# A change to a kernel

A Trainium2 kernel in raw Bass. Each change is traced through the code before it is run; then its result is given, and at the end why.

## The inputs

From the reference program:

~~~python
kernel_name = 'mk_seq_postln_d1_jaxref_r4_68da40'
~~~

The reference program's inputs, by name, type and shape:

~~~text
L0_attn_x: float32 [8, 2048, 256]
L0_attn_q_w: float32 [256, 256]
L0_attn_q_b: float32 [256]
L0_attn_k_w: float32 [256, 256]
L0_attn_k_b: float32 [256]
L0_attn_v_w: float32 [256, 256]
L0_attn_v_b: float32 [256]
L0_attn_conv_w: float32 [256, 1, 3]
L0_attn_conv_b: float32 [256]
L0_attn_out_w: float32 [256, 256]
L0_attn_out_b: float32 [256]
L0_ffn_ln_gamma: float32 [256]
L0_ffn_ln_beta: float32 [256]
L0_ffn_fc1_q: int32 [256, 1024]
L0_ffn_fc1_scales: float32 [2, 1024]
L0_ffn_fc1_bias: float32 [1024]
L0_ffn_fc2_q: int32 [1024, 256]
L0_ffn_fc2_scales: float32 [8, 256]
L0_ffn_fc2_bias: float32 [256]
~~~

## The kernel

This version passes the check below. Parts that the changes do not touch are left out, as marked.

~~~python
from contextlib import ExitStack
import concourse.bass as bass
from concourse import mybir
F32 = mybir.dt.float32
F32R = mybir.dt.float32r
I32 = mybir.dt.int32
ALU = mybir.AluOpType
ACT = mybir.ActivationFunctionType
AX = mybir.AxisListType
P = 128
B, N, C = 8, 2048, 256
H, D = 16, 16
NK = N // 2
F = 1024
QB = 512
NB = B * N // QB
BPB = N // QB
CC = C // P
FC = F // P
TT = QB // P
KB = QB // 2
KT = NK // P
G = 4
HG = H // G
KMAX = 3 * D
VC = 2 * D
STEPS = G * KT
LEAD = 12
EPS = 1e-5
QB_C, KB_C, VB_C, CB_C, GA_C, BE_C, CW_C, B1_C = 0, 2, 4, 6, 8, 10, 12, 18
NCOLS = B1_C + FC
OB_R, B2_R, S1_R, S2_R = 0, C, 2 * C, 2 * C + CC * F
NROWS = S2_R + FC * C
def build_layer(nc, x, wq_t, wk_t, wv_t, wo_t, w1_q, w2_q, cols, rows, out):
    x_blk = x.rearrange("(n t p) c -> n p t c", t=TT, p=P)
    out_blk = out.rearrange("(n t p) c -> n p t c", t=TT, p=P)
    scratch = lambda name, shape: nc.dram_tensor(name, shape, F32, kind="Internal").ap()
    q_hi_d, q_lo_d = scratch("q_hi_d", [NB, C, QB]), scratch("q_lo_d", [NB, C, QB])
    k_hi_d, k_lo_d = scratch("k_hi_d", [B, C, NK]), scratch("k_lo_d", [B, C, NK])
    v_d = scratch("v_d", [B, NK, H * VC])
    num_d, den_d = scratch("num_d", [NB, C, QB]), scratch("den_d", [NB, C, QB])
    with ExitStack() as whole:
        keep = lambda name, shape, dt=F32: whole.enter_context(nc.sbuf_tensor(name, shape, dt))
        col = keep("col", [P, NCOLS])
        ident = keep("ident", [P, P])
        wo = keep("wo", [P, CC, C])
# ... lines 47 to 58 left out
def stage(nc):
    ctx = ExitStack()
    sb = lambda name, shape, dt=F32: ctx.enter_context(nc.sbuf_tensor(name, shape, dt))
    ps = lambda name, shape: ctx.enter_context(nc.psum_tensor(name, shape, F32))
    sem = lambda name: ctx.enter_context(nc.semaphore(name))
    return ctx, sb, ps, sem
def setup(nc, e):
    col, ident, wo, b1, b1_half, ob, b2_half = (e[k] for k in ("col", "ident", "wo", "b1", "b1_half", "ob", "b2_half"))
    w1_hi, w1_lo, w2_hi, w2_lo, qb_scaled, minus_half = (
        e[k] for k in ("w1_hi", "w1_lo", "w2_hi", "w2_lo", "qb_scaled", "minus_half"))
    ctx, sb, ps, sem = stage(nc)
    with ctx:
# ... lines 71 to 74 left out
        ones, half, quarter = sb("ones", [P, P]), sb("half", [1, P]), sb("quarter", [1, P])
# ... lines 76 to 85 left out
        NS = (CC * F + FC * C) // 512
# ... lines 87 to 89 left out
        def _(sp):
            for dst, src in loads:
                if len(src.shape) == 3:
                    src = src.rearrange("(a p) n -> p a n", p=P) if src.shape[0] != P else src
                elif src.shape[0] != dst.shape[0]:
                    src = src.rearrange("(a p) n -> p a n", p=P)
                sp.dma_start(dst, src).then_inc(loaded, 16)
            sp.wait_ge(loaded, all_loaded)
        @block.gpsimd
        def _(pool):
            pool.memset(ident[:, :], 0.0).then_inc(masked, 1)
            pool.memset(ones[:, :], 1.0).then_inc(consts, 1)
            pool.memset(half[:, :], 0.5).then_inc(consts, 1)
            pool.memset(quarter[:, :], 0.25).then_inc(consts, 1)
            pool.memset(minus_half[:, :], -0.5).then_inc(consts, 1)
            pool.wait_ge(masked, 1)
            pool.affine_select(out=ident[:, :], in_=ident[:, :], compare_op=ALU.not_equal, fill=1.0, base=0,
                               pattern=[[-1, P]], channel_multiplier=1).then_inc(masked, 1)
        @block.tensor
        def _(pe):
            pe.wait_ge(consts, 4)
            pe.wait_ge(loaded, all_loaded)
            for i in range(NS):
                if i >= 2:
                    pe.wait_ge(scale_used, i - 1)
                lhs = ones[0:1, :] if i < W1S else quarter[:, :]
                pe.matmul(scale_ps[i % 2][:, :], lhs, row[:, S1_R + 512 * i:S1_R + 512 * (i + 1)],
                          start=True, stop=True).then_inc(scale_up, 1)
            pe.wait_ge(vb_up, CC)
            for c in range(CC):
                pe.matmul(ob_ps[:, :], vb_wide[:, c, :], wo[:, c, :], start=c == 0, stop=False)
            pe.matmul(ob_ps[:, :], ones[0:1, :], row[:, OB_R:OB_R + C], start=False, stop=True).then_inc(bias_up, 1)
            pe.matmul(b2_ps[:, :], half[:, :], row[:, B2_R:B2_R + C], start=True, stop=True).then_inc(bias_up, 1)
            pe.wait_ge(w1_up, W1S)
            for f in range(FC):
                for c in range(CC):
                    last = pe.matmul(b1_ps[:, f:f + 1], w1_f[:, c, f * P:(f + 1) * P], col[:, BE_C + c:BE_C + c + 1],
                                     start=c == 0, stop=c == CC - 1)
            last.then_inc(bias_up, 1)
        @block.vector
        def _(dve):
            dve.wait_ge(consts, 4)
            dve.wait_ge(loaded, all_loaded)
            for c in range(CC):
                dve.tensor_scalar(vb_wide[:, c, :], ones[:, :], col[:, VB_C + c:VB_C + c + 1], None,
                                  ALU.mult).then_inc(vb_up, 1)
            dve.tensor_scalar(qb_scaled[:, :], col[:, QB_C:QB_C + CC], float(D) ** -0.5, None, ALU.mult)
            steps = 0
# ... lines 138 to 170 left out
def project(nc, e):
    x_blk, col, ident, wq, wk, wv, qb_scaled = (e[k] for k in ("x_blk", "col", "ident", "wq", "wk", "wv", "qb_scaled"))
    q_hi_d, q_lo_d, k_hi_d, k_lo_d, v_d = (e[k] for k in ("q_hi_d", "q_lo_d", "k_hi_d", "k_lo_d", "v_d"))
    ctx, sb, ps, sem = stage(nc)
    with ctx:
        two = range(2)
# ... lines 177 to 197 left out
        ST = 5 * 16
# ... lines 199 to 201 left out
            def load(m, j):
                sp.wait_ge(turned, CC * (m + 1))
                sp.wait_ge(begun, 1)
                sp.dma_start(x_in[j % 2][:, :, :], x_blk[m]).then_inc(x_loaded[j % 2], 16)
# ... lines 206 to 235 left out
        def _(pe):
            with pe.Fori(0, B) as b:
                for j in range(BPB):
# ... lines 239 to 247 left out
                    for h in range(CC):
                        pe.wait_ge(q_up, CC * m + h + 1)
                        for c in range(CC):
                            last = pe.matmul(q_ps[h][:, :], wq[:, c, h * P:(h + 1) * P], x_t[i][:, c, 1:QB + 1],
                                             start=c == 0, stop=c == CC - 1)
                        last.then_inc(q_mm, 1)
                    pe.wait_ge(conv_up, 1 + CC * m + CC)
                    pe.wait_ge(k_up, 1 + CC * m)
                    for h in range(CC):
                        for c in range(CC):
                            last = pe.matmul(k_ps[:, h, :], wk[:, c, h * P:(h + 1) * P], conv[i][:, c, :],
                                             start=c == 0, stop=c == CC - 1)
                    last.then_inc(k_mm, 1)
                    pe.wait_ge(v_up, 1 + m)
                    for t in range(KB // P):
                        for c in range(CC):
                            last = pe.matmul(v_ps[:, t, :], conv[i][:, c, t * P:(t + 1) * P], wv[:, c, :],
                                             start=c == 0, stop=c == CC - 1)
                    last.then_inc(v_mm, 1)
        @block.scalar
        def _(act):
            act.sem_inc(xt_up, CC)
            act.sem_inc(q_up, CC)
            act.wait_ge(ones_up, 2)
            with act.Fori(0, B) as b:
                for j in range(BPB):
                    m, i = BPB * b + j, j % 2
                    before = BPB * ST // 2 * b + ST * (j // 2)
                    act.wait_ge(q_mm, 1 + CC * m)
                    act.wait_ge(edge_up, 1 + m)
                    for c in range(CC):
                        act.wait_ge(turned, CC * m + c + 1 + 2 * CC)
                        nc.scalar.activation(x_t[i][:, c, 1:QB + 1], xt_ps[c][:, :], ACT.Copy).then_inc(xt_up, 1)
                    act.wait_ge(lo_up, 1 + 2 * m)
                    for h in range(CC):
                        act.wait_ge(q_mm, 1 + CC * m + h + 1)
                        nc.scalar.activation(q_f[i][:, h, :], q_ps[h][:, :], ACT.Identity,
                                             bias=qb_scaled[:, h:h + 1], scale=float(D) ** -0.5).then_inc(q_up, 1)
                    act.wait_ge(k_mm, m + 1)
                    for h in range(CC):
                        nc.scalar.activation(k_f[i][:, h, :], k_ps[:, h, :], ACT.Identity,
                                             bias=col[:, KB_C + h:KB_C + h + 1]).then_inc(k_up, 1)
                    act.wait_ge(stored[i], 1 + before)
                    act.wait_ge(v_mm, 1 + m + 1)
                    nc.scalar.activation(v_f[i][:, :, :, 0:D], v_ps[:, :, :].rearrange("p t (h d) -> p t h d", h=H),
                                         ACT.Copy).then_inc(v_up, 1)
        @block.vector
        def _(dve):
            with dve.Fori(0, B) as b:
                for j in range(BPB):
# ... lines 298 to 308 left out
                    for c in range(CC):
                        dve.tensor_scalar(acc[0][:, c, :], x_t[i][:, c, 0:QB:2], w(c, 0), col[:, CB_C + c:CB_C + c + 1],
                                          ALU.mult, ALU.add).then_inc(acc_up, 1)
                    for c in range(CC):
                        dve.wait_ge(acc_up, 2 * CC * m + c + 1)
                        dve.scalar_tensor_tensor(out=acc[1][:, c, :], in0=x_t[i][:, c, 1:QB:2], scalar=w(c, 1),
                                                 in1=acc[0][:, c, :], op0=ALU.mult, op1=ALU.add).then_inc(acc_up, 1)
                    for c in range(CC):
                        dve.wait_ge(acc_up, 2 * CC * m + CC + c + 1)
                        dve.scalar_tensor_tensor(out=conv[i][:, c, :], in0=x_t[i][:, c, 2:QB + 1:2], scalar=w(c, 2),
                                                 in1=acc[1][:, c, :], op0=ALU.mult, op1=ALU.add).then_inc(conv_up, 1)
                    dve.wait_ge(stored[i], 1 + before)
                    dve.wait_ge(q_up, CC * m + 2 * CC)
# ... lines 322 to 325 left out
        def _(pool):
            for i in two:
                pool.memset(v_f[i][:, :, :, :], 1.0).then_inc(ones_up, 1)
            with pool.Fori(0, B) as b:
                for j in range(BPB):
                    m, i = BPB * b + j, j % 2
                    pool.wait_ge(stored[i], 1 + BPB * ST // 2 * b + ST * (j // 2))
                    pool.wait_ge(hi_up, 2 * m + 1)
                    pool.tensor_tensor(q_lo[i][:, :, :], q_f[i][:, :, :], q_hi[i][:, :, :].bitcast(F32),
                                       ALU.subtract).then_inc(lo_up, 1)
                    pool.wait_ge(hi_up, 2 * m + 2)
                    pool.tensor_tensor(k_lo[i][:, :, :], k_f[i][:, :, :], k_hi[i][:, :, :].bitcast(F32),
                                       ALU.subtract).then_inc(lo_up, 1)
def attention(nc, e):
    q_hi_d, q_lo_d, k_hi_d, k_lo_d, v_d, num_d, den_d, ident = (
        e[k] for k in ("q_hi_d", "q_lo_d", "k_hi_d", "k_lo_d", "v_d", "num_d", "den_d", "ident"))
    ctx, sb, ps, sem = stage(nc)
    with ctx:
        two, groups = range(2), range(G)
        q_s = [sb(f"q_s{g}", [P, HG, QB], F32R) for g in groups]
        k_s = [sb(f"k_s{g}", [P, 2, NK], F32R) for g in groups]
        v_s = [sb(f"v_s{g}", [P, KT, HG, VC]) for g in groups]
        probs = [sb(f"probs{i}", [P, HG, QB]) for i in two]
        half_max = [sb(f"half_max{i}", [P, TT * HG, 2]) for i in two]
        neg_max = [sb(f"neg_max{i}", [P, TT * HG]) for i in two]
        max_row = [sb(f"max_row{i}", [HG, QB], F32R) for i in two]
        o_sb = [sb(f"o_sb{i}", [P, QB]) for i in two]
        score_ps = [ps(f"score_ps{i}", [P, 2, QB]) for i in two]
        first_ps = [ps(f"first_ps{i}", [P, 512]) for i in two]
        pv_ps, turn_ps = ps("pv_ps", [P, QB]), ps("turn_ps", [HG, QB])
        q_loaded = [sem(f"q_loaded{g}") for g in groups]
        kv_loaded = [sem(f"kv_loaded{g}") for g in groups]
        m_loaded = [sem(f"m_loaded{g}") for g in groups]
        o_stored = [sem(f"o_stored{i}") for i in two]
        first_mm, first_used, maxed, turned, row_up = (
            sem(n) for n in ("first_mm", "first_used", "maxed", "max_turned", "row_up"))
        scored, exped, pv_done, o_up, ones_up = (sem(n) for n in ("scored", "exped", "pv_done", "o_up", "k_ones_up"))
        begun = sem("sp_begun2")
        QL, KVL, ML, OS = 6 * 16, 7 * 16, 16, 2 * HG * 16
        half_rows = range(2)
        block = ctx.enter_context(nc.Block())
        @block.sync
        def _(sp):
            def load_q(n, g):
                for h in half_rows:
                    for r, src in enumerate((q_hi_d, q_hi_d, q_lo_d)):
                        heads = src[n][g * HG * D:(g + 1) * HG * D, :].rearrange("(a h d) t -> h d a t", h=2, d=D)
                        at = h * KMAX + r * D
                        sp.dma_start(q_s[g][at:at + D, h::2, :].bitcast(F32), heads[h]).then_inc(q_loaded[g], 16)
            def load_kv(b, g):
                for h in half_rows:
                    for r, src in enumerate((k_hi_d, k_lo_d, k_hi_d)):
                        heads = src[b][g * HG * D:(g + 1) * HG * D, :].rearrange("(a h d) t -> h d a t", h=2, d=D)
                        at = h * KMAX + r * D
                        sp.dma_start(k_s[g][at:at + D, :, :].bitcast(F32), heads[h]).then_inc(kv_loaded[g], 16)
                vs = v_d[b].rearrange("(t p) c -> p t c", p=P)[:, :, g * HG * VC:(g + 1) * HG * VC]
                sp.dma_start(v_s[g][:, :, :, :].rearrange("p t h c -> p t (h c)"), vs).then_inc(kv_loaded[g], 16)
            def load_max(n, g):
                sp.wait_ge(row_up, 1 + G * n + g + 1)
                sp.wait_ge(begun, 1)
                sp.dma_start(q_s[g][P - 1:P, :, :].bitcast(F32), max_row[g % 2][:, :].bitcast(F32))\
                    .then_inc(m_loaded[g], 16)
            def one_block(n, refill, next_kv):
                for g in groups:
                    if g + 1 < G:
                        load_max(n, g + 1)
                    elif refill:
                        load_max(n + 1, 0)
                    if refill:
                        if next_kv is None:
                            sp.wait_ge(scored, 2 * (STEPS * n + KT * (g + 1)))
                        else:
                            sp.wait_ge(pv_done, STEPS * n + KT * (g + 1) + 2)
                            sp.wait_ge(begun, 1)
                            load_kv(next_kv, g)
                            sp.wait_ge(kv_loaded[g], KVL * (next_kv + 1))
                        sp.wait_ge(begun, 1)
                        load_q(n + 1, g)
                    sp.wait_ge(o_up, 1 + G * n + g + 1)
                    sp.wait_ge(begun, 1)
                    for h in range(HG):
                        rows = slice((g * HG + h) * D, (g * HG + h + 1) * D)
                        o = o_sb[g % 2]
                        sp.dma_start(num_d[n][rows, :], o[h * VC:h * VC + D, :]).then_inc(o_stored[g % 2], 16)
                        sp.dma_start(den_d[n][rows, :], o[h * VC + D:(h + 1) * VC, :]).then_inc(o_stored[g % 2], 16)
            sp.sem_inc(begun, 1)
            for given in (*o_stored, *m_loaded, o_up, row_up):
                sp.sem_inc(given, 1)
# ... lines 414 to 416 left out
            for g in groups:
                sp.wait_ge(kv_loaded[g], KVL)
                load_q(0, g)
            load_max(0, 0)
# ... lines 421 to 425 left out
            for i in two:
                sp.wait_ge(o_stored[i], 1 + OS * NB * G // 2)
        @block.gpsimd
        def _(pool):
            for g in groups:
                pool.memset(q_s[g][:, :, :].bitcast(F32), 0.0).then_inc(ones_up, 1)
        @block.tensor
        def _(pe):
            def first(n, part, u):
                g, r = part // KT % G, part % KT
                n1 = n + part // STEPS
                if r == 0 and u == 0:
                    pe.wait_ge(q_loaded[g], QL * (n1 + 1))
                t, a, h, keys = r // 2, r % 2, u % 2, u // 2
                pe.wait_ge(first_used, 4 * (STEPS * n + part) + u + 1)
                pe.matmul(first_ps[u % 2][:, :], q_s[g][0:P - 1, 2 * a + h, t * P:(t + 1) * P],
                          k_s[g][0:P - 1, a, keys * 512:(keys + 1) * 512], start=True, stop=True)\
                    .then_inc(first_mm, 1)
            def turn_max(n, g):
                pe.wait_ge(row_up, 1 + G * n + g)
                pe.wait_ge(maxed, G * n + g + 1)
                for t in range(TT):
                    last = pe.transpose(turn_ps[:, t * P:(t + 1) * P], neg_max[g % 2][:, t * HG:(t + 1) * HG],
                                        ident[:, :])
                last.then_inc(turned, 1)
            def scores(n, s, a):
                n, s = (n + 1, 0) if s == STEPS else (n, s)
                g, t = s // KT, s % KT
                if t == 0 and a == 0:
                    pe.wait_ge(m_loaded[g], 1 + ML * (n + 1))
                pe.wait_ge(exped, 2 * (STEPS * n + s) + a + 1)
                for h in half_rows:
                    last = pe.matmul(score_ps[a][:, h, :], k_s[g][:, a, t * P:(t + 1) * P],
                                     q_s[g][:, 2 * a + h, :], start=True, stop=True)
                last.then_inc(scored, 1)
            def weigh(n, s):
                g, t = s // KT, s % KT
                if t == 0:
                    pe.wait_ge(o_up, 1 + G * n + g)
                pe.wait_ge(exped, 2 * (STEPS * n + s) + 4)
                for h in range(HG):
                    last = pe.matmul(pv_ps[h * VC:(h + 1) * VC, :], v_s[g][:, t, h, :], probs[s % 2][:, h, :],
                                     start=t == 0, stop=t == KT - 1)
                last.then_inc(pv_done, 1)
            def one_block(n, more):
                for s in range(STEPS):
                    ahead = more or s + LEAD < STEPS
                    follow = more or s + 1 < STEPS
                    if ahead:
                        first(n, s + LEAD, 0)
                    if follow:
                        scores(n, s + 1, 0)
                    if ahead:
                        first(n, s + LEAD, 1)
                    if follow:
                        scores(n, s + 1, 1)
                    if ahead:
                        first(n, s + LEAD, 2)
                    weigh(n, s)
                    if ahead:
                        first(n, s + LEAD, 3)
                    if s % KT == (2 * KT - LEAD) % KT:
                        g = s // KT + 1
                        if g < G:
                            turn_max(n, g)
                        elif more:
                            turn_max(n + 1, 0)
            pe.sem_inc(first_used, 2)
            pe.sem_inc(exped, 2)
            for part in range(LEAD):
                for u in range(4):
                    first(0, part, u)
                if part == KT:
                    turn_max(0, 0)
            scores(0, 0, 0)
            scores(0, 0, 1)
            with pe.Fori(0, NB - 1) as n:
# ... lines 503 to 505 left out
        def _(act):
            def exps(n, s):
                n, s = (n + 1, 0) if s == STEPS else (n, s)
                k = STEPS * n + s
                for a in range(2):
                    if a == 0:
                        act.wait_ge(pv_done, k + 1)
                    act.wait_ge(scored, 2 * k + a + 1)
                    nc.scalar.activation(probs[s % 2][:, 2 * a:2 * a + 2, :], score_ps[a][:, :, :], ACT.Exp)\
                        .then_inc(exped, 1)
            def one_block(n, more):
                for s in range(STEPS):
                    if more or s + 1 < STEPS:
                        exps(n, s + 1)
                    if s % KT == KT - 1:
                        g = s // KT
                        act.wait_ge(o_stored[g % 2], 1 + OS * 2 * n + OS * (g // 2))
                        act.wait_ge(pv_done, STEPS * n + s + 1 + 2)
                        nc.scalar.activation(o_sb[g % 2][:, :], pv_ps[:, :], ACT.Copy).then_inc(o_up, 1)
            act.sem_inc(pv_done, 2)
            exps(0, 0)
            with act.Fori(0, NB - 1) as n:
                one_block(n, True)
            one_block(NB - 1, False)
        @block.vector
        def _(dve):
            def maxima(n, part):
                g, r = part // KT % G, part % KT
                t, a = r // 2, r % 2
                for u in range(4):
                    h, keys = u % 2, u // 2
                    i = 4 * (STEPS * n + part) + u
                    dve.wait_ge(first_mm, i + 1)
                    c = t * HG + 2 * a + h
                    dve.reduce_max(half_max[g % 2][:, c, keys:keys + 1], first_ps[u % 2][:, :], AX.X)\
                        .then_inc(first_used, 1)
                if r == KT - 1:
                    k = (part + 1) // KT
                    dve.wait_ge(first_used, 4 * (STEPS * n + part + 1) + 2)
                    dve.tensor_reduce(neg_max[g % 2][:, :], half_max[g % 2][:, :, :], AX.X, ALU.max, negate=True)\
                        .then_inc(maxed, 1)
            def rows(n, g):
                back = G * n + g - 2
                slot, full = (g - 2, n + 1) if g >= 2 else (g + 2, n)
                dve.wait_ge(m_loaded[slot], 1 + ML * full)
                dve.wait_ge(turned, G * n + g + 1)
                dve.tensor_copy(max_row[g % 2][:, :], turn_ps[:, :]).then_inc(row_up, 1)
            def one_block(n, more):
                for s in range(STEPS):
                    if more or s + LEAD < STEPS:
                        maxima(n, s + LEAD)
                    if s % KT == (2 * KT - LEAD) % KT:
                        g = s // KT + 1
                        if g < G:
                            rows(n, g)
                        elif more:
                            rows(n + 1, 0)
            for g in groups:
                dve.memset(k_s[g][2 * KMAX:P, :, :].bitcast(F32), 1.0).then_inc(ones_up, 1)
            for part in range(LEAD):
                maxima(0, part)
                if part == KT:
                    rows(0, 0)
            with dve.Fori(0, NB - 1) as n:
                one_block(n, True)
            one_block(NB - 1, False)
def finish(nc, e):
    x_blk, out_blk, num_d, den_d, ident, wo = (e[k] for k in ("x_blk", "out_blk", "num_d", "den_d", "ident", "wo"))
    w1_hi, w1_lo, w2_hi, w2_lo, b1, b1_half, ob, b2_half, minus_half = (
        e[k] for k in ("w1_hi", "w1_lo", "w2_hi", "w2_lo", "b1", "b1_half", "ob", "b2_half", "minus_half"))
    ctx, sb, ps, sem = stage(nc)
    with ctx:
        two = range(2)
        RING = 4
        x_in = [sb(f"x_res{i}", [P, TT, C]) for i in two]
        num = [sb(f"num{i}", [P, CC, QB]) for i in two]
        den = [sb(f"den{i}", [P, CC, QB]) for i in two]
        rden = sb("rden", [P, CC, QB])
        attn = [sb(f"attn{i}", [P, CC, QB]) for i in two]
        x_ob = sb("x_ob", [P, TT, C])
        r1 = sb("r1", [P, TT, C])
# ... lines 587 to 602 left out
        fc2_ps = [ps(f"fc2_ps{i}", [P, 2, C]) for i in two]
        in_loaded = [sem(f"in_loaded{i}") for i in two]
        out_stored = [sem(f"out_stored{i}") for i in two]
        rden_up, attn_up, xob_up, proj_mm, r1_up = (sem(n) for n in ("rden_up", "attn_up", "xob_up", "proj_mm", "r1_up"))
        st = [sem(f"st{i}") for i in range(3)]
        pw = [sem(f"pw{i}") for i in range(3)]
        x1_up, x1b_up, hid_up, ht_mm, hhi_up, hlo_up = (
            sem(n) for n in ("x1_up", "x1b_up", "hid_up", "ht_mm", "hhi_up", "hlo_up"))
        fc1_mm, pre_up, act_up, ahi_up, alo_up, fc2_mm, r3_up, y_up = (
            sem(n) for n in ("fc1_mm", "pre_up", "act_up", "ahi_up", "alo_up", "fc2_mm", "r3_up", "y_up"))
        sp_begun = sem("sp_begun3")
        LD = 3 * 16
        SN = 2 * TT + 1
        block = ctx.enter_context(nc.Block())
        def loop(eng, body):
            with eng.Fori(0, NB // 2 - 1) as i:
                for j in two:
                    body(2 * i + j, i, j, True)
            body(NB - 2, NB // 2 - 1, 0, True)
            body(NB - 1, NB // 2 - 1, 1, False)
        def after(i, j):
            return (i, 1) if j == 0 else (i + 1, 0)
        @block.sync
        def _(sp):
            def load(n, j):
                by_row = lambda a: a.rearrange("(c p) n -> p c n", p=P)
                sp.dma_start(x_in[j][:, :, :], x_blk[n]).then_inc(in_loaded[j], 16)
                sp.dma_start(num[j][:, :, :], by_row(num_d[n])).then_inc(in_loaded[j], 16)
                sp.dma_start(den[j][:, :, :], by_row(den_d[n])).then_inc(in_loaded[j], 16)
            def store(n, j):
                sp.wait_ge(y_up, TT * n + TT)
                sp.wait_ge(sp_begun, 1)
                sp.dma_start(out_blk[n], y_out[j][:, :, :]).then_inc(out_stored[j], 16)
            sp.sem_inc(sp_begun, 1)
            for given in (fc1_mm, attn_up, ht_mm, *out_stored, hlo_up, r1_up, r3_up, proj_mm):
                sp.sem_inc(given, 1)
            for j in two:
                load(j, j)
            with sp.Fori(0, NB // 2 - 1) as i:
                for j in two:
                    n = 2 * i + j
                    sp.wait_ge(xob_up, n + 1)
                    sp.wait_ge(sp_begun, 1)
                    load(n + 2, j)
                    store(n, j)
            for j in two:
                store(NB - 2 + j, j)
            for j in two:
                sp.wait_ge(out_stored[j], 1 + 16 * NB // 2)
        @block.tensor
        def _(pe):
            def project_out(n, j):
                pe.wait_ge(attn_up, 1 + n + 1)
                for t in range(TT):
                    if t % 2 == 0:
                        pe.wait_ge(r1_up, 1 + 2 * n)
                    for c in range(CC):
                        last = pe.matmul(proj_ps[t // 2][:, t % 2, :], attn[j][:, c, t * P:(t + 1) * P], wo[:, c, :],
                                         start=c == 0, stop=c == CC - 1)
                    if t % 2:
                        last.then_inc(proj_mm, 1)
            def turn_hidden(n):
                pe.wait_ge(hid_up, TT * n + TT)
                pe.wait_ge(hlo_up, 1 + CC * n)
                for c in range(CC):
                    for t in range(TT):
                        last = pe.transpose(ht_ps[c][:, t * P:(t + 1) * P], hid[:, t, c * P:(c + 1) * P], ident[:, :])
                    last.then_inc(ht_mm, 1)
            def fc1(n):
                pe.wait_ge(hlo_up, 1 + CC * n + CC)
                for f in range(FC):
                    pe.wait_ge(pre_up, FC * 2 * n + 2 * f + 2)
                    cut = slice(f * P, (f + 1) * P)
                    pairs = [(w, h, c) for c in range(CC) for w, h in ((w1_hi, h_hi), (w1_lo, h_hi), (w1_hi, h_lo))]
                    for i, (w, h, c) in enumerate(pairs):
                        last = pe.matmul(fc1_ps[f % 2][:, :], w[:, c, cut], h[:, c, :], start=i == 0,
                                         stop=i == len(pairs) - 1)
                    last.then_inc(fc1_mm, 1)
            def fc2(n):
                pe.wait_ge(alo_up, FC * n + FC + RING)
                pe.wait_ge(r3_up, 1 + 2 * n)
                for t in range(TT):
                    cut = slice(t * P, (t + 1) * P)
                    for f in range(FC):
                        for i, (a, w) in enumerate(((a_hi, w2_hi), (a_hi, w2_lo), (a_lo, w2_hi))):
                            last = pe.matmul(fc2_ps[t // 2][:, t % 2, :], a[:, f, cut], w[:, f, :],
                                             start=f == 0 and i == 0, stop=f == FC - 1 and i == 2)
                    if t % 2:
                        last.then_inc(fc2_mm, 1)
            def body(n, i, j, more):
                fc1(n)
                if more:
                    project_out(n + 1, 1 - j)
                fc2(n)
                if more:
                    turn_hidden(n + 1)
            project_out(0, 0)
            turn_hidden(0)
            loop(pe, body)
        @block.scalar
        def _(act):
            def hidden_hi(n):
                act.wait_ge(fc1_mm, 1 + FC * n)
                for c in range(CC):
                    act.wait_ge(ht_mm, 1 + CC * n + c + 1)
                    nc.scalar.activation(h_hi[:, c, :], ht_ps[c][:, :], ACT.Copy).then_inc(hhi_up, 1)
            def body(n, i, j, more):
                for f in range(FC):
                    act.wait_ge(act_up, FC * n + f + 1)
                    act.wait_ge(fc1_mm, 1 + FC * n + f + 1)
                    nc.scalar.activation(tanh[f % 2][:, :], fc1_ps[f % 2][:, :], ACT.Tanh,
                                         bias=b1_half[:, f:f + 1], scale=0.5).then_inc(pre_up, 1)
                    nc.scalar.activation(y[f % 2][:, :], fc1_ps[f % 2][:, :], ACT.Identity,
                                         bias=b1[:, f:f + 1]).then_inc(pre_up, 1)
                if more:
                    hidden_hi(n + 1)
            act.sem_inc(pre_up, 4)
            act.sem_inc(act_up, 2)
            hidden_hi(0)
            loop(act, body)
        @block.vector
        def _(dve):
# ... lines 725 to 732 left out
            def normalise(n, k, src, dst, up):
                dve.wait_ge(pw[k], n + 1)
                for t in range(TT):
                    dve.tensor_scalar(dst[:, t, :], src[:, t, :], mv[k][:, t, 0:1], rstd[k][:, t:t + 1],
                                      ALU.subtract, ALU.mult).then_inc(up, 1)
            def denominators(n, half, j):
                dve.wait_ge(in_loaded[j], LD * (half + 1))
                dve.wait_ge(attn_up, 1 + n)
                dve.reciprocal(rden[:, :, :], den[j][:, :, :]).then_inc(rden_up, 1)
            def before_ffn(n, j):
                dve.wait_ge(xob_up, n + 1)
                for a in two:
                    dve.wait_ge(proj_mm, 1 + 2 * n + a + 1)
                    dve.tensor_tensor(r1[:, 2 * a:2 * a + 2, :], proj_ps[a][:, :, :], x_ob[:, 2 * a:2 * a + 2, :],
                                      ALU.add).then_inc(r1_up, 1)
                dve.wait_ge(r1_up, 1 + 2 * n + 2)
                statistics(n, 0, r1)
                normalise(n, 0, r1, x1[j], x1_up)
                dve.wait_ge(x1_up, TT * n + TT)
                statistics(n, 1, x1[j])
                dve.wait_ge(ht_mm, 1 + CC * n)
                normalise(n, 1, x1[j], hid, hid_up)
                for c in range(CC):
                    dve.wait_ge(hhi_up, CC * n + c + 1)
                    dve.tensor_tensor(h_lo[:, c, :], ht_ps[c][:, :], h_hi[:, c, :].bitcast(F32), ALU.subtract)\
                        .then_inc(hlo_up, 1)
            def last_norm(n, half, j):
                dve.wait_ge(x1b_up, n + 1)
                for a in two:
                    dve.wait_ge(fc2_mm, 2 * n + a + 1)
                    dve.tensor_tensor(r3[:, 2 * a:2 * a + 2, :], fc2_ps[a][:, :, :],
                                      x1_b2[j][:, 2 * a:2 * a + 2, :], ALU.add).then_inc(r3_up, 1)
                dve.wait_ge(r3_up, 1 + 2 * n + 2)
                statistics(n, 2, r3)
                dve.wait_ge(out_stored[j], 1 + 16 * half)
                normalise(n, 2, r3, y_out[j], y_up)
            def upper(n, f):
                dve.wait_ge(act_up, FC * n + f + 3)
                dve.tensor_copy(a_hi[:, f, :], act_f[f % RING][:, :]).then_inc(ahi_up, 1)
            def body(n, i, j, more):
                half, other = after(i, j)
                if more:
                    denominators(n + 1, half, other)
                for f in range(FC):
                    dve.wait_ge(alo_up, FC * n + f + 1)
                    dve.wait_ge(pre_up, FC * 2 * n + 2 * f + 2 + 4)
                    dve.scalar_tensor_tensor(out=act_f[f % RING][:, :], in0=tanh[f % 2][:, :], scalar=1.0,
                                             in1=y[f % 2][:, :], op0=ALU.add, op1=ALU.mult).then_inc(act_up, 1)
                    if f:
                        upper(n, f - 1)
                upper(n, FC - 1)
                if more:
                    before_ffn(n + 1, other)
                last_norm(n, i, j)
            dve.sem_inc(alo_up, RING)
            denominators(0, 0, 0)
            before_ffn(0, 0)
            loop(dve, body)
        @block.gpsimd
        def _(pool):
            def root(n, k):
                pool.wait_ge(st[k], SN * (n + 1))
                pool.tensor_tensor(rstd[k][:, :], var_e[k][:, :], minus_half[:, :], ALU.pow).then_inc(pw[k], 1)
            def inputs(n, half, j):
                pool.wait_ge(proj_mm, 1 + 2 * n)
                pool.wait_ge(rden_up, n + 1)
                pool.tensor_tensor(attn[j][:, :, :], num[j][:, :, :], rden[:, :, :], ALU.mult).then_inc(attn_up, 1)
                pool.wait_ge(r1_up, 1 + 2 * n)
                pool.tensor_tensor(x_ob[:, :, :], x_in[j][:, :, :], ob[:, :, :], ALU.add).then_inc(xob_up, 1)
            def norms(n, j):
                root(n, 0)
                root(n, 1)
                pool.wait_ge(x1_up, TT * n + TT)
                pool.tensor_tensor(x1_b2[j][:, :, :], x1[j][:, :, :], b2_half[:, :, :], ALU.add).then_inc(x1b_up, 1)
            def body(n, i, j, more):
                half, other = after(i, j)
                if more:
                    inputs(n + 1, half, other)
                for f in range(FC):
                    pool.wait_ge(ahi_up, FC * n + f + 1)
                    pool.tensor_tensor(a_lo[:, f, :], act_f[f % RING][:, :], a_hi[:, f, :].bitcast(F32), ALU.subtract)\
                        .then_inc(alo_up, 1)
                if more:
                    norms(n + 1, other)
                root(n, 2)
            inputs(0, 0, 0)
            norms(0, 0)
            loop(pool, body)
def kernel(L0_attn_x, L0_attn_q_w, L0_attn_q_b, L0_attn_k_w, L0_attn_k_b, L0_attn_v_w, L0_attn_v_b, L0_attn_conv_w,
# ... lines 822 to 826 left out
    def by_channel(v):
        return np.asarray(v).reshape(-1, P).T
# ... lines 829 to 832 left out
    rows = np.concatenate([np.asarray(v).reshape(1, -1) for v in (L0_attn_out_b, L0_ffn_fc2_bias, L0_ffn_fc1_scales,
                                                                  L0_ffn_fc2_scales)], axis=1)
# ... lines 835 to 843 left out
    args = {k: nc.dram_tensor(k + "_in", v.shape, mybir.dt.from_np(v.dtype), kind="ExternalInput").ap()
            for k, v in arrays.items()}
    out = nc.dram_tensor("y_out_d", (B * N, C), F32, kind="ExternalOutput").ap()
# ... lines 847 to 850 left out
~~~

## The check

Each version is built for the chip and then run in the instruction-level simulator with its race detector on. The run must end, and the outputs must be finite and agree with the reference within bounds. A version can fail by a data race, a semaphore race, a deadlock, NaN or inf, wrong values, a read of memory that it has not written, or a refusal by the build. The simulator fills memory that was never written with NaN and refuses most reads of bytes that still belong to an earlier tile.

## Change 1, to the kernel above

~~~diff
--- before.py
+++ after.py
@@ -38,7 +38,8 @@
     q_hi_d, q_lo_d = scratch("q_hi_d", [NB, C, QB]), scratch("q_lo_d", [NB, C, QB])
     k_hi_d, k_lo_d = scratch("k_hi_d", [B, C, NK]), scratch("k_lo_d", [B, C, NK])
     v_d = scratch("v_d", [B, NK, H * VC])
-    num_d, den_d = scratch("num_d", [NB, C, QB]), scratch("den_d", [NB, C, QB])
+    o_d = scratch("o_d", [NB, H, VC, QB])
+    rden_d = scratch("rden_d", [NB, H, QB])
     with ExitStack() as whole:
         keep = lambda name, shape, dt=F32: whole.enter_context(nc.sbuf_tensor(name, shape, dt))
         col = keep("col", [P, NCOLS])
@@ -337,11 +338,12 @@
                     pool.tensor_tensor(k_lo[i][:, :, :], k_f[i][:, :, :], k_hi[i][:, :, :].bitcast(F32),
                                        ALU.subtract).then_inc(lo_up, 1)
 def attention(nc, e):
-    q_hi_d, q_lo_d, k_hi_d, k_lo_d, v_d, num_d, den_d, ident = (
-        e[k] for k in ("q_hi_d", "q_lo_d", "k_hi_d", "k_lo_d", "v_d", "num_d", "den_d", "ident"))
+    q_hi_d, q_lo_d, k_hi_d, k_lo_d, v_d, o_d, ident = (
+        e[k] for k in ("q_hi_d", "q_lo_d", "k_hi_d", "k_lo_d", "v_d", "o_d", "ident"))
     ctx, sb, ps, sem = stage(nc)
     with ctx:
         two, groups = range(2), range(G)
+        RING = 3
         q_s = [sb(f"q_s{g}", [P, HG, QB], F32R) for g in groups]
         k_s = [sb(f"k_s{g}", [P, 2, NK], F32R) for g in groups]
         v_s = [sb(f"v_s{g}", [P, KT, HG, VC]) for g in groups]
@@ -351,8 +353,8 @@
         max_row = [sb(f"max_row{i}", [HG, QB], F32R) for i in two]
         o_sb = [sb(f"o_sb{i}", [P, QB]) for i in two]
         score_ps = [ps(f"score_ps{i}", [P, 2, QB]) for i in two]
-        first_ps = [ps(f"first_ps{i}", [P, 512]) for i in two]
-        pv_ps, turn_ps = ps("pv_ps", [P, QB]), ps("turn_ps", [HG, QB])
+        spare_ps = [ps(f"spare_ps{i}", [P, QB]) for i in range(RING)]
+        pv_ps = ps("pv_ps", [P, QB])
         q_loaded = [sem(f"q_loaded{g}") for g in groups]
         kv_loaded = [sem(f"kv_loaded{g}") for g in groups]
         m_loaded = [sem(f"m_loaded{g}") for g in groups]
@@ -361,8 +363,12 @@
             sem(n) for n in ("first_mm", "first_used", "maxed", "max_turned", "row_up"))
         scored, exped, pv_done, o_up, ones_up = (sem(n) for n in ("scored", "exped", "pv_done", "o_up", "k_ones_up"))
         begun = sem("sp_begun2")
-        QL, KVL, ML, OS = 6 * 16, 7 * 16, 16, 2 * HG * 16
+        QL, KVL, ML, OS = 6 * 16, 7 * 16, 16, 16
         half_rows = range(2)
+        TURN = (2 * KT - LEAD) % KT
+        def bank(s, u):
+            return spare_ps[(4 * s + u + (s - TURN - 1 + KT) // KT) % RING]
+        assert (4 * STEPS + G) % RING == 0
         block = ctx.enter_context(nc.Block())
         @block.sync
         def _(sp):
@@ -403,11 +409,8 @@
                         load_q(n + 1, g)
                     sp.wait_ge(o_up, 1 + G * n + g + 1)
                     sp.wait_ge(begun, 1)
-                    for h in range(HG):
-                        rows = slice((g * HG + h) * D, (g * HG + h + 1) * D)
-                        o = o_sb[g % 2]
-                        sp.dma_start(num_d[n][rows, :], o[h * VC:h * VC + D, :]).then_inc(o_stored[g % 2], 16)
-                        sp.dma_start(den_d[n][rows, :], o[h * VC + D:(h + 1) * VC, :]).then_inc(o_stored[g % 2], 16)
+                    heads = o_d[n][g * HG:(g + 1) * HG, :, :].rearrange("h c t -> (h c) t")
+                    sp.dma_start(heads, o_sb[g % 2][:, :]).then_inc(o_stored[g % 2], 16)
             sp.sem_inc(begun, 1)
             for given in (*o_stored, *m_loaded, o_up, row_up):
                 sp.sem_inc(given, 1)
@@ -437,15 +440,21 @@
                 if r == 0 and u == 0:
                     pe.wait_ge(q_loaded[g], QL * (n1 + 1))
                 t, a, h, keys = r // 2, r % 2, u % 2, u // 2
-                pe.wait_ge(first_used, 4 * (STEPS * n + part) + u + 1)
-                pe.matmul(first_ps[u % 2][:, :], q_s[g][0:P - 1, 2 * a + h, t * P:(t + 1) * P],
+                s = part - LEAD
+                if s % KT == TURN + 1 and u == RING - 1 and s > TURN - KT:
+                    pe.wait_ge(row_up, 1 + G * n + (s - TURN - 1 + KT) // KT + 1)
+                else:
+                    near = s % KT == TURN + 1 and u < RING - 1
+                    pe.wait_ge(first_used, 4 * (STEPS * n + part) + u + 1 + near)
+                pe.matmul(bank(s, u)[:, :], q_s[g][0:P - 1, 2 * a + h, t * P:(t + 1) * P],
                           k_s[g][0:P - 1, a, keys * 512:(keys + 1) * 512], start=True, stop=True)\
                     .then_inc(first_mm, 1)
-            def turn_max(n, g):
-                pe.wait_ge(row_up, 1 + G * n + g)
+            def turn_max(n, s, more):
+                g = (s - TURN) // KT + 1
                 pe.wait_ge(maxed, G * n + g + 1)
+                pe.wait_ge(first_used, 4 * STEPS * n + (4 * (s + LEAD) + 2 if more else 4 * STEPS) + RING)
                 for t in range(TT):
-                    last = pe.transpose(turn_ps[:, t * P:(t + 1) * P], neg_max[g % 2][:, t * HG:(t + 1) * HG],
+                    last = pe.transpose(bank(s, 4)[0:HG, t * P:(t + 1) * P], neg_max[g % 2][:, t * HG:(t + 1) * HG],
                                         ident[:, :])
                 last.then_inc(turned, 1)
             def scores(n, s, a):
@@ -484,19 +493,15 @@
                     weigh(n, s)
                     if ahead:
                         first(n, s + LEAD, 3)
-                    if s % KT == (2 * KT - LEAD) % KT:
-                        g = s // KT + 1
-                        if g < G:
-                            turn_max(n, g)
-                        elif more:
-                            turn_max(n + 1, 0)
-            pe.sem_inc(first_used, 2)
+                    if s % KT == TURN and (more or s + KT < STEPS):
+                        turn_max(n, s, more or s + LEAD < STEPS)
+            pe.sem_inc(first_used, RING)
             pe.sem_inc(exped, 2)
             for part in range(LEAD):
                 for u in range(4):
                     first(0, part, u)
-                if part == KT:
-                    turn_max(0, 0)
+                if part - LEAD == TURN - KT:
+                    turn_max(0, part - LEAD, True)
             scores(0, 0, 0)
             scores(0, 0, 1)
             with pe.Fori(0, NB - 1) as n:
@@ -537,40 +542,36 @@
                     i = 4 * (STEPS * n + part) + u
                     dve.wait_ge(first_mm, i + 1)
                     c = t * HG + 2 * a + h
-                    dve.reduce_max(half_max[g % 2][:, c, keys:keys + 1], first_ps[u % 2][:, :], AX.X)\
+                    dve.reduce_max(half_max[g % 2][:, c, keys:keys + 1], bank(part - LEAD, u)[:, :], AX.X)\
                         .then_inc(first_used, 1)
                 if r == KT - 1:
-                    k = (part + 1) // KT
-                    dve.wait_ge(first_used, 4 * (STEPS * n + part + 1) + 2)
+                    dve.wait_ge(first_used, 4 * (STEPS * n + part + 1) + RING)
                     dve.tensor_reduce(neg_max[g % 2][:, :], half_max[g % 2][:, :, :], AX.X, ALU.max, negate=True)\
                         .then_inc(maxed, 1)
-            def rows(n, g):
-                back = G * n + g - 2
+            def rows(n, s):
+                g = (s - TURN) // KT + 1
+                n, g = (n + 1, 0) if g == G else (n, g)
                 slot, full = (g - 2, n + 1) if g >= 2 else (g + 2, n)
                 dve.wait_ge(m_loaded[slot], 1 + ML * full)
                 dve.wait_ge(turned, G * n + g + 1)
-                dve.tensor_copy(max_row[g % 2][:, :], turn_ps[:, :]).then_inc(row_up, 1)
+                dve.tensor_copy(max_row[g % 2][:, :], bank(s, 4)[0:HG, :]).then_inc(row_up, 1)
             def one_block(n, more):
                 for s in range(STEPS):
                     if more or s + LEAD < STEPS:
                         maxima(n, s + LEAD)
-                    if s % KT == (2 * KT - LEAD) % KT:
-                        g = s // KT + 1
-                        if g < G:
-                            rows(n, g)
-                        elif more:
-                            rows(n + 1, 0)
+                    if s % KT == TURN and (more or s + KT < STEPS):
+                        rows(n, s)
             for g in groups:
                 dve.memset(k_s[g][2 * KMAX:P, :, :].bitcast(F32), 1.0).then_inc(ones_up, 1)
             for part in range(LEAD):
                 maxima(0, part)
-                if part == KT:
-                    rows(0, 0)
+                if part - LEAD == TURN - KT:
+                    rows(0, part - LEAD)
             with dve.Fori(0, NB - 1) as n:
                 one_block(n, True)
             one_block(NB - 1, False)
 def finish(nc, e):
-    x_blk, out_blk, num_d, den_d, ident, wo = (e[k] for k in ("x_blk", "out_blk", "num_d", "den_d", "ident", "wo"))
+    x_blk, out_blk, o_d, rden_d, ident, wo = (e[k] for k in ("x_blk", "out_blk", "o_d", "rden_d", "ident", "wo"))
     w1_hi, w1_lo, w2_hi, w2_lo, b1, b1_half, ob, b2_half, minus_half = (
         e[k] for k in ("w1_hi", "w1_lo", "w2_hi", "w2_lo", "b1", "b1_half", "ob", "b2_half", "minus_half"))
     ctx, sb, ps, sem = stage(nc)
@@ -579,8 +580,9 @@
         RING = 4
         x_in = [sb(f"x_res{i}", [P, TT, C]) for i in two]
         num = [sb(f"num{i}", [P, CC, QB]) for i in two]
-        den = [sb(f"den{i}", [P, CC, QB]) for i in two]
-        rden = sb("rden", [P, CC, QB])
+        rden = [sb(f"rden{i}", [P, CC, QB]) for i in two]
+        DEN = NB * H // P
+        dens, rdens = sb("dens", [P, DEN, QB]), sb("rdens", [P, DEN, QB])
         attn = [sb(f"attn{i}", [P, CC, QB]) for i in two]
         x_ob = sb("x_ob", [P, TT, C])
         r1 = sb("r1", [P, TT, C])
@@ -603,6 +605,8 @@
         fc2_ps = [ps(f"fc2_ps{i}", [P, 2, C]) for i in two]
         in_loaded = [sem(f"in_loaded{i}") for i in two]
         out_stored = [sem(f"out_stored{i}") for i in two]
+        den_loaded = [sem(f"den_loaded{k}") for k in range(DEN)]
+        rden_stored = [sem(f"rden_stored{k}") for k in range(DEN)]
         rden_up, attn_up, xob_up, proj_mm, r1_up = (sem(n) for n in ("rden_up", "attn_up", "xob_up", "proj_mm", "r1_up"))
         st = [sem(f"st{i}") for i in range(3)]
         pw = [sem(f"pw{i}") for i in range(3)]
@@ -611,7 +615,7 @@
         fc1_mm, pre_up, act_up, ahi_up, alo_up, fc2_mm, r3_up, y_up = (
             sem(n) for n in ("fc1_mm", "pre_up", "act_up", "ahi_up", "alo_up", "fc2_mm", "r3_up", "y_up"))
         sp_begun = sem("sp_begun3")
-        LD = 3 * 16
+        LD = (1 + 2 * CC) * 16
         SN = 2 * TT + 1
         block = ctx.enter_context(nc.Block())
         def loop(eng, body):
@@ -625,10 +629,12 @@
         @block.sync
         def _(sp):
             def load(n, j):
-                by_row = lambda a: a.rearrange("(c p) n -> p c n", p=P)
                 sp.dma_start(x_in[j][:, :, :], x_blk[n]).then_inc(in_loaded[j], 16)
-                sp.dma_start(num[j][:, :, :], by_row(num_d[n])).then_inc(in_loaded[j], 16)
-                sp.dma_start(den[j][:, :, :], by_row(den_d[n])).then_inc(in_loaded[j], 16)
+                for c in range(CC):
+                    heads = slice(c * P // D, (c + 1) * P // D)
+                    sp.dma_start(num[j][:, c, :], o_d[n][heads, 0:D, :]).then_inc(in_loaded[j], 16)
+                    each_row = rden_d[n][heads, :].unsqueeze(1).to_broadcast([P // D, D, QB])
+                    sp.dma_start(rden[j][:, c, :], each_row).then_inc(in_loaded[j], 16)
             def store(n, j):
                 sp.wait_ge(y_up, TT * n + TT)
                 sp.wait_ge(sp_begun, 1)
@@ -636,8 +642,19 @@
             sp.sem_inc(sp_begun, 1)
             for given in (fc1_mm, attn_up, ht_mm, *out_stored, hlo_up, r1_up, r3_up, proj_mm):
                 sp.sem_inc(given, 1)
-            for j in two:
-                load(j, j)
+            all_dens = o_d.rearrange("n h c t -> (n h) c t")[:, D, :]
+            all_rdens = rden_d.rearrange("n h t -> (n h) t")
+            for k in range(DEN):
+                sp.dma_start(dens[:, k, :], all_dens[k * P:(k + 1) * P, :]).then_inc(den_loaded[k], 16)
+            for k in range(DEN):
+                sp.wait_ge(rden_up, k + 1)
+                sp.dma_start(all_rdens[k * P:(k + 1) * P, :], rdens[:, k, :]).then_inc(rden_stored[k], 16)
+                if k == 0:
+                    sp.wait_ge(rden_stored[0], 16)
+                    for j in two:
+                        load(j, j)
+            for k in range(1, DEN):
+                sp.wait_ge(rden_stored[k], 16)
             with sp.Fori(0, NB // 2 - 1) as i:
                 for j in two:
                     n = 2 * i + j
@@ -653,9 +670,8 @@
         def _(pe):
             def project_out(n, j):
                 pe.wait_ge(attn_up, 1 + n + 1)
+                pe.wait_ge(r1_up, 1 + 2 * n)
                 for t in range(TT):
-                    if t % 2 == 0:
-                        pe.wait_ge(r1_up, 1 + 2 * n)
                     for c in range(CC):
                         last = pe.matmul(proj_ps[t // 2][:, t % 2, :], attn[j][:, c, t * P:(t + 1) * P], wo[:, c, :],
                                          start=c == 0, stop=c == CC - 1)
@@ -668,9 +684,10 @@
                     for t in range(TT):
                         last = pe.transpose(ht_ps[c][:, t * P:(t + 1) * P], hid[:, t, c * P:(c + 1) * P], ident[:, :])
                     last.then_inc(ht_mm, 1)
-            def fc1(n):
-                pe.wait_ge(hlo_up, 1 + CC * n + CC)
-                for f in range(FC):
+            def fc1(n, tiles):
+                if tiles[0] == 0:
+                    pe.wait_ge(hlo_up, 1 + CC * n + CC)
+                for f in tiles:
                     pe.wait_ge(pre_up, FC * 2 * n + 2 * f + 2)
                     cut = slice(f * P, (f + 1) * P)
                     pairs = [(w, h, c) for c in range(CC) for w, h in ((w1_hi, h_hi), (w1_lo, h_hi), (w1_hi, h_lo))]
@@ -678,10 +695,11 @@
                         last = pe.matmul(fc1_ps[f % 2][:, :], w[:, c, cut], h[:, c, :], start=i == 0,
                                          stop=i == len(pairs) - 1)
                     last.then_inc(fc1_mm, 1)
-            def fc2(n):
-                pe.wait_ge(alo_up, FC * n + FC + RING)
-                pe.wait_ge(r3_up, 1 + 2 * n)
-                for t in range(TT):
+            def fc2(n, tiles):
+                if tiles[0] == 0:
+                    pe.wait_ge(alo_up, FC * n + FC + RING)
+                    pe.wait_ge(r3_up, 1 + 2 * n)
+                for t in tiles:
                     cut = slice(t * P, (t + 1) * P)
                     for f in range(FC):
                         for i, (a, w) in enumerate(((a_hi, w2_hi), (a_hi, w2_lo), (a_lo, w2_hi))):
@@ -690,12 +708,14 @@
                     if t % 2:
                         last.then_inc(fc2_mm, 1)
             def body(n, i, j, more):
-                fc1(n)
+                fc1(n, range(FC // 2))
                 if more:
                     project_out(n + 1, 1 - j)
-                fc2(n)
+                fc1(n, range(FC // 2, FC))
+                fc2(n, range(TT - 1))
                 if more:
                     turn_hidden(n + 1)
+                fc2(n, range(TT - 1, TT))
             project_out(0, 0)
             turn_hidden(0)
             loop(pe, body)
@@ -735,10 +755,6 @@
                 for t in range(TT):
                     dve.tensor_scalar(dst[:, t, :], src[:, t, :], mv[k][:, t, 0:1], rstd[k][:, t:t + 1],
                                       ALU.subtract, ALU.mult).then_inc(up, 1)
-            def denominators(n, half, j):
-                dve.wait_ge(in_loaded[j], LD * (half + 1))
-                dve.wait_ge(attn_up, 1 + n)
-                dve.reciprocal(rden[:, :, :], den[j][:, :, :]).then_inc(rden_up, 1)
             def before_ffn(n, j):
                 dve.wait_ge(xob_up, n + 1)
                 for a in two:
@@ -771,8 +787,6 @@
                 dve.tensor_copy(a_hi[:, f, :], act_f[f % RING][:, :]).then_inc(ahi_up, 1)
             def body(n, i, j, more):
                 half, other = after(i, j)
-                if more:
-                    denominators(n + 1, half, other)
                 for f in range(FC):
                     dve.wait_ge(alo_up, FC * n + f + 1)
                     dve.wait_ge(pre_up, FC * 2 * n + 2 * f + 2 + 4)
@@ -785,7 +799,9 @@
                     before_ffn(n + 1, other)
                 last_norm(n, i, j)
             dve.sem_inc(alo_up, RING)
-            denominators(0, 0, 0)
+            for k in range(DEN):
+                dve.wait_ge(den_loaded[k], 16)
+                dve.reciprocal(rdens[:, k, :], dens[:, k, :]).then_inc(rden_up, 1)
             before_ffn(0, 0)
             loop(dve, body)
         @block.gpsimd
@@ -795,8 +811,8 @@
                 pool.tensor_tensor(rstd[k][:, :], var_e[k][:, :], minus_half[:, :], ALU.pow).then_inc(pw[k], 1)
             def inputs(n, half, j):
                 pool.wait_ge(proj_mm, 1 + 2 * n)
-                pool.wait_ge(rden_up, n + 1)
-                pool.tensor_tensor(attn[j][:, :, :], num[j][:, :, :], rden[:, :, :], ALU.mult).then_inc(attn_up, 1)
+                pool.wait_ge(in_loaded[j], LD * (half + 1))
+                pool.tensor_tensor(attn[j][:, :, :], num[j][:, :, :], rden[j][:, :, :], ALU.mult).then_inc(attn_up, 1)
                 pool.wait_ge(r1_up, 1 + 2 * n)
                 pool.tensor_tensor(x_ob[:, :, :], x_in[j][:, :, :], ob[:, :, :], ALU.add).then_inc(xob_up, 1)
             def norms(n, j):
~~~

### Trace

1. Hunks in order.
- build_layer: `num_d`, `den_d` become `o_d` [32,16,32,512] and `rden_d` [32,16,512].
- attention: `first_ps` (2) and `turn_ps` become a ring of three `spare_ps`. `bank(s, u)` picks the slot, OS drops to 16, and each group is stored by one DMA.
- `first`, `turn_max`, `maxima`: new or changed waits on `first_used` and `row_up`. The wait on `row_up` in `turn_max` goes.
- finish buffers: `den` goes, `rden` is doubled, `dens` and `rdens` [128,4,512] come, with `den_loaded` and `rden_stored`. LD is 80.
- finish SP: a reciprocal pass through DRAM, with per-c loads.
- finish PE: `fc1` and `fc2` are split around `project_out` and `turn_hidden`.
- finish DVE and Pool: `denominators` goes, and Pool waits on `in_loaded`.

2. Constants: KT = 8, STEPS = 32, LEAD = 12, TURN = 4, NB = 32. PSUM in attention: score 4 banks, spare 3, pv 1, total 8, as the Trainium skill allows.

3. Does `bank` give turns their own slot? The slot is 4s+u+(s+3)//8. At s=4: u=3 gives 19, the turn (u=4) gives 20. At s=5: u=0 gives 21. Each turn owns one number. At the block seam, bank(32,u) is 132+u, and 132 % 3 = 0, equal to bank(0,u). PE and DVE both index by part-LEAD. The seam is consistent.

4. Are the waits tight enough? With `pe.sem_inc(first_used, RING)`, the count is reductions done + 3. An ordinary tile i reuses the slot of i-3 and needs i+1, which is written. At s=5, u=0 sits at 21 and reuses 18, which is u=2 of s=4, index i-2, so it needs i+2: `near` gives it. u=1 at 22 reuses 19, index i-2, again i+2. u=2 at 23 reuses the turn's 20 and waits `row_up`. u=3 at 24 reuses 21, its own u=0, i+1. All are covered.

5. First trips: s=-12 has slots -50..-47, and s=-11 starts at -45, so one number is skipped with no turn there. i=4 in bank 0 follows i=2 and waits 6, meaning 3 done. i=5 in bank 1 follows i=3 and waits 7, 4 done. i=6 in bank 2 follows i=1 and waits 7. `s > TURN - KT` keeps s=-11 off `row_up`. At s=-3, u=2 the `row_up` wait is 2, one given plus rows(0,0). Correct.

6. Turn WAR, with the old `row_up` wait gone: the turn at s=4 takes slot 20 and reuses 17, u=1 of part 16. It needs 66 done, so 69; the line gives 4*16+2+3 = 69. In the last block s=20 has no firsts after s=19, and the line waits 128+3, every reduction. The total reached is exactly that. At s=28 in the loop g = 4, so `maxed` 4n+5 and neg_max[0] are those of (n+1, 0). DVE's `rows` renames to (n+1, 0) likewise. The WAR on `neg_max` holds because DVE itself waited `turned` in the previous `rows` of that parity.

7. Does the new `row_up` wait in `first` close a cycle? At s=29, u=2 needs 1+4n+5, rows(n+1,0). That needs `turned`, already issued at s=28, and m_loaded[2] at 1+16(n+1), from load_max(n,2). SP issues this in its g=1 round after the o_up of g=0, past step 8. rows(n,1) needs m_loaded[3] from the preceding block's g=2 round, after o_up of its g=1 at about step 16. DVE issues maxima(part 16) before `rows`, so the turn's 69 is reachable. No cycle.

8. Store: o_sb row h*32+c matches "(h c) t", 128 rows. Each o_stored gets two stores of 16 per block; ACT waits 1+32n+16*(g//2), and the final wait is 1+16*64. Counts agree. o_d[n,h,0:16] is the numerator. Row 16 is one of sixteen equal sums from the ones columns of `v_f`.

9. Reciprocals: DEN = 32*16/128 = 4. Chunk k covers n = 8k..8k+7. DVE waits `den_loaded[k]`, and SP waits rden_up k+1 before storing. load(0) and load(1) follow `sp.wait_ge(rden_stored[0], 16)`; chunks 1 to 3 are waited before the Fori that loads n = 2 on. The Trainium skill asks for the full 16 of each DMA, and each has its own semaphore. Every byte of `rden_d` read is written first.

10. Are the loads legal in shape? num[j][:, c, :] is [128,512] and the source [8,16,512], with strides 16384, 512, 1; counts agree and order (h d) is the channel. The passing `load_max` pairs [1,4,512] with [4,512], so unequal shapes go through, though that differs by a unit dimension and a partition count rather than a real merge. The rden source repeats by step 0; the Trainium skill says a source may repeat. What the builder does in balancing [8,16,512] against [128,512] is not printed; a residual risk, not a finding.

11. `in_loaded`: 1+2+2 = 5 DMAs, LD = 80. Pool waits it before reading num, rden and x_in. Refill of slot j waits xob_up n+1, after Pool's multiply on the same queue, the protection `num` had. attn WAR: `proj_mm` 1+2n remains in `inputs`. The removed `denominators` carried waits for its own old buffers and, through `rden_up`, for Pool's reads of num and x_in; Pool's own wait on `in_loaded` now serves those.

12. finish PE: project_out(n+1) in mid fc1 needs attn from Pool, which does that before its a_lo loop and waits on no fc1 of n. DVE at f=4 needs a_lo of f=0, which Pool reaches independently. turn_hidden(n+1) needs hid from before_ffn(n+1), whose proj_mm is already issued; DVE's h_lo needs those transposes, and last_norm(n) then needs fc2 t=3, issued after. No cycle.

13. WAR with fc2 t=3 late: a_hi of n+1 is written after last_norm(n) waited fc2_mm 2n+2, and a_lo follows ahi_up. h_hi waits all fc1_mm of n. In fc2_ps[1], t=2 is complete before t=3's start clears bits, so its data stays.

14. Space: SBUF grows by 24576-12288 = 12288 bytes in finish; the full total includes left-out lines. The printed and plainly implied tiles come to some 197,000 of about 212,800. How `e` is filled is left out (build_layer), so its new keys cannot be checked.

15. No fault follows from the printed lines. The riskiest access is the transpose into bank(s, 4): its old contents are guarded by `first_used` 4*(s+LEAD)+2+RING, its reuse by the `row_up` wait at u == RING-1. The remaining doubt is the builder's handling of the new DMA shapes. The forecast is a pass.

Verdict before the run: it passes the check (chance of passing: 83 in 100).

### Result

The version passed the check.

## Why change 1 passed

A near version failed with a data race:

~~~text
PsumBankConflict: PSUM bank conflict (core 0): PE WRITE(spare_ps2) and the earlier DVE READ(spare_ps2) both use PSUM bank 6, partitions 0-31, and nothing orders them: the earlier instruction is DVE instruction #470 and engine PE is only synchronized with DVE instructions through #469.
Prior Instruction I-5072 : DVE TensorReduce wait:S[first_mm]>=R[DVE_tmp_5069] out=[dt.float32@half_max0_set+2:[[32, 128], [1, 1]]] in=[dt.float32@spare_ps2_set:[[512, 128], [1, 512]]] op=AluOpType.max axis=AxisListType.X  update:S[first_used]++1
[cut]
~~~

From that version to this one:

~~~diff
--- before.py
+++ after.py
@@ -450,8 +450,8 @@
                           k_s[g][0:P - 1, a, keys * 512:(keys + 1) * 512], start=True, stop=True)\
                     .then_inc(first_mm, 1)
-            def turn_max(n, s):
+            def turn_max(n, s, more):
                 g = (s - TURN) // KT + 1
                 pe.wait_ge(maxed, G * n + g + 1)
-                pe.wait_ge(first_used, 4 * STEPS * n + min(4 * (s + LEAD) + 2, 4 * STEPS) + RING)
+                pe.wait_ge(first_used, 4 * STEPS * n + (4 * (s + LEAD) + 2 if more else 4 * STEPS) + RING)
                 for t in range(TT):
                     last = pe.transpose(bank(s, 4)[0:HG, t * P:(t + 1) * P], neg_max[g % 2][:, t * HG:(t + 1) * HG],
@@ -495,5 +495,5 @@
                         first(n, s + LEAD, 3)
                     if s % KT == TURN and (more or s + KT < STEPS):
-                        turn_max(n, s)
+                        turn_max(n, s, more or s + LEAD < STEPS)
             pe.sem_inc(first_used, RING)
             pe.sem_inc(exped, 2)
@@ -502,5 +502,5 @@
                     first(0, part, u)
                 if part - LEAD == TURN - KT:
-                    turn_max(0, part - LEAD)
+                    turn_max(0, part - LEAD, True)
             scores(0, 0, 0)
             scores(0, 0, 1)
~~~

The riskiest place is `turn_max`. Its transpose writes `bank(s, 4)`, the bank three ring slots after `bank(s, 1)`, with the old `row_up` wait gone.

At s=20 inside the Fori, part 32 has u=1 at index 129 and slot 83. The turn takes slot 86, and both are bank 2. DVE must have finished 130 reductions. The line `(4 * (s + LEAD) + 2 if more else 4 * STEPS) + RING` asks 133 from the block's base, which is 130 plus the 3 given.

The near version capped this with `min(..., 4 * STEPS)`, giving 131, or 128 done. PE's strongest wait there was its own `first` at u=3, 132, or 129 done. That matches the message: synchronized through #469, unordered with #470. The pair is pinned: `half_max0_set+2` is u=1 of an even group, and part 32 is group 0.

The cap belongs only to the last block, where s=20 has no part 32 and the count ends at 128+3; an uncapped 133 there would wait for ever (not run). The argument `more or s + LEAD < STEPS` makes that distinction.

The deciding rule, from the message and the Trainium skill's PSUM page, is that a TensorE write and a VectorE read of one bank and quadrant must be ordered.

On a chip. No chip run of this version is shown, and a pass in the simulator leaves that open.

The trace in hindsight. The forecast was right. Step 6 looked at the deciding line: "4*16+2+3 = 69" at s=4 and 128+3 at the last block's s=20, both correct on recount, but both the same in the near version. It did not write out the loop's s=20, where the value is 133 and where the near version raced; the same line covers it. Step 10's doubt about the DMA shapes and step 14's about the keys of `e` are settled for the build and simulator. Step 14's "some 197,000" rests on left-out lines; the pass shows only that the tiles fit.

To carry over. When a PSUM ring's reuse wait is capped for a shorter last block, recompute it in the steady loop where part s + LEAD lies past the block seam, here s=20 and s=28. The cap must not lower the count for reads that do exist there.
